# A change to a kernel

A Trainium2 kernel in Tile for eight cores. Each change is traced through the code before it is run; then its result is given, and at the end why.

## The inputs

From the reference program:

~~~python
kernel_name = 'mk_seq_preln_d1_jaxref_r4_aba6a8'
~~~

The reference program's inputs, by name, type and shape, before any split over the cores:

~~~text
L0_attn_x: bfloat16 [8, 1024, 256]
L0_attn_gamma: bfloat16 [256]
L0_attn_Wq: bfloat16 [256, 1024]
L0_attn_Wkv: bfloat16 [256, 2048]
L0_attn_W_bilinear: bfloat16 [16, 64, 64]
L0_attn_Wo: bfloat16 [1024, 256]
L0_ffn_ln1_g: bfloat16 [256]
L0_ffn_ln1_b: bfloat16 [256]
L0_ffn_w1: bfloat16 [1024, 256]
L0_ffn_b1: bfloat16 [1024]
L0_ffn_ln2_g: bfloat16 [1024]
L0_ffn_ln2_b: bfloat16 [1024]
L0_ffn_w2: bfloat16 [256, 1024]
L0_ffn_b2: bfloat16 [256]
~~~

## The kernel

This version passes the check below.

~~~python
import numpy as np
import concourse.bass as bass
import concourse.tile as tile
from concourse import mybir
FP32 = mybir.dt.float32
FP16 = mybir.dt.float16
BF16 = mybir.dt.bfloat16
ACT = mybir.ActivationFunctionType
ALU = mybir.AluOpType
AX = mybir.AxisListType
N = 1024
DIM = 256
NT = 8
NP = 8
EPS = 1e-5
def input_shard_spec():
    return {"L0_attn_x": (("core_a", "core_b", "hbm"), None, None)}
def _tables():
    d = 64
    theta = (1.0 / np.float32(10000.0) ** (np.arange(0, d, 2, dtype=np.float32) / np.float32(d))).astype(np.float32)
    fr = np.arange(N, dtype=np.float32)[:, None] * theta[None, :]
    emb = np.concatenate([fr, fr], axis=-1).astype(np.float32)
    c, s = np.cos(emb).T, np.sin(emb).T
    idx = np.arange(64)
    sgn = np.where(idx % 2 == 0, -1.0, 1.0)[:, None]
    cos2 = np.concatenate([c, c], 0)
    sin_signed = np.concatenate([s * sgn] * 2, 0)
    sin_partner = np.concatenate([s[idx ^ 1] * -sgn] * 2, 0)
    perm = (np.arange(128)[None, :] * 8 + np.arange(8)[:, None]).reshape(-1)
    tab = np.stack([cos2, sin_signed, sin_partner], 1)[:, :, perm].astype(np.float16)
    return tab
def kernel(tc, ins, outs):
    nc = tc.nc
    I = {k[3:]: v[tuple(slice(None) for _ in v.shape)] for k, v in ins.items()}
    out = outs[0]
    tab_np = _tables()
    tab_d = nc.inline_tensor(tab_np, name="rope_tab")
    eye_d = nc.inline_tensor(np.eye(128, dtype=np.float16), name="eye16")
    from contextlib import ExitStack
    with ExitStack() as st:
        cp = st.enter_context(tc.sbuf_pool(name="const", bufs=1))
        wp = st.enter_context(tc.sbuf_pool(name="work", bufs=2))
        dp = st.enter_context(tc.tile_pool(name="dram", bufs=1, space=bass.MemoryType.DRAM))
        psS = st.enter_context(tc.psum_pool(name="psS", bufs=3))
        psM = st.enter_context(tc.psum_pool(name="psM", bufs=2))
        evacs = []
        def late(f, *a, **k):
            evacs.append(lambda: f(*a, **k))
        evacs_v = []
        def late_v(f, *a, **k):
            evacs_v.append(lambda: f(*a, **k))
        def flush_v():
            for f in evacs_v:
                f()
            evacs_v.clear()
        def flush(both=True):
            if both:
                flush_v()
            for f in evacs:
                f()
            evacs.clear()
        qlive = set()
        qforce = [False]
        held = [0]
        used = [0]
        def mtile(shape, dt=FP32):
            return psM.tile(shape, dt, name="m", tag="m")
        ET = mybir.EngineType
        st.enter_context(tc.manual_schedule(engines={ET.PE, ET.DVE, ET.Activation, ET.Pool, ET.SP}))
        x_sb = cp.tile([128, NT, DIM], BF16, name="x_sb")
        xv = I["attn_x"][0].rearrange("(p t) d -> p t d", p=128)
        wq = cp.tile([128, 2, 1024], BF16, name="wq")
        wkv = cp.tile([128, 2, 2048], BF16, name="wkv")
        wkv_v = I["attn_Wkv"].rearrange("(c p) n -> p c n", p=128)
        ident = cp.tile([128, 128], FP16, name="ident")
        identb = cp.tile([128, 128], BF16, name="identb")
        vecs = cp.tile([128, 6, 2], BF16, name="vecs")
        tab = cp.tile([128, 3, 1024], FP16, name="tab")
        bd = cp.tile([128, NP, 128], BF16, name="bd")
        bdp = cp.tile([128, NP, 128], BF16, name="bdp")
        wo = cp.tile([128, 8, DIM], BF16, name="wo")
        b1f = cp.tile([128, 8], FP32, name="b1f")
        hv = cp.tile([128, 3, 8], BF16, name="hv")
        b2bc = cp.tile([128, DIM], BF16, name="b2bc")
        wt = wp.tile([128, 2, 8, DIM], BF16, name="g", tag="g", bufs=1)
        wz = wp.tile([128, 2, 8, DIM], BF16, name="gq", tag="gq", bufs=1)
        w1t = wt[:, 0].rearrange("p a b -> p (a b)")
        w2t = wt[:, 1].rearrange("p a b -> p (a b)")
        neg = wz[:, 0].rearrange("p a b -> p (a b)")
        nc.sync.dma_start(out=x_sb[:, 0:4], in_=xv[:, 0:4])
        nc.scalar.dma_start(out=x_sb[:, 4:8], in_=xv[:, 4:8])
        nc.gpsimd.dma_start(out=ident[:], in_=eye_d[:, :])
        nc.vector.memset(bd[:], 0.0)
        nc.vector.memset(bdp[:], 0.0)
        nc.gpsimd.dma_start(out=vecs[:, 0, :], in_=I["attn_gamma"].rearrange("(c p) -> p c", p=128), allow_slow_non_contiguous=True)
        nc.sync.dma_start(out=wkv[:, :, 0:1024], in_=wkv_v[:, :, 0:1024])
        nc.scalar.dma_start(out=wq[:], in_=I["attn_Wq"].rearrange("(c p) n -> p c n", p=128))
        nc.sync.dma_start(out=tab[:], in_=tab_d[:, :, :])
        W = I["attn_W_bilinear"]
        for par in range(2):
            o = 64 * par
            wv_ = W[par::2].rearrange("q d e -> d q e")
            (nc.sync if par else nc.scalar).dma_start(out=bd[o:o + 64, :, o:o + 64], in_=wv_)
            (nc.sync if par else nc.scalar).dma_start(out=bdp[o:o + 64:2, :, o:o + 64], in_=wv_[1::2])
            (nc.sync if par else nc.scalar).dma_start(out=bdp[o + 1:o + 64:2, :, o:o + 64], in_=wv_[0::2])
        def late_loads():
            nc.sync.dma_start_transpose(out=w1t.rearrange("p (a b) -> p a b", a=2), in_=I["ffn_w1"])
            nc.sync.dma_start_transpose(out=wt[:, 1], in_=I["ffn_w2"])
        def late_loads2():
            nc.gpsimd.dma_start(out=wkv[:, :, 1024:2048], in_=wkv_v[:, :, 1024:2048])
            nc.gpsimd.dma_start(out=hv[:, 1, :], in_=I["ffn_ln2_g"].rearrange("(c p) -> p c", p=128), allow_slow_non_contiguous=True)
            nc.gpsimd.dma_start(out=hv[:, 2, :], in_=I["ffn_ln2_b"].rearrange("(c p) -> p c", p=128), allow_slow_non_contiguous=True)
            nc.gpsimd.dma_start(out=vecs[:, 1, :], in_=I["ffn_ln1_g"].rearrange("(c p) -> p c", p=128), allow_slow_non_contiguous=True)
            nc.gpsimd.dma_start(out=vecs[:, 2, :], in_=I["ffn_ln1_b"].rearrange("(c p) -> p c", p=128), allow_slow_non_contiguous=True)
            nc.gpsimd.dma_start(out=hv[:, 0, :], in_=I["ffn_b1"].rearrange("(c p) -> p c", p=128), allow_slow_non_contiguous=True)
            nc.gpsimd.dma_start(out=b2bc[:], in_=I["ffn_b2"].partition_broadcast(128))
            nc.gpsimd.dma_start(out=wo[:], in_=I["attn_Wo"].rearrange("(c p) n -> p c n", p=128))
        st6 = cp.tile([128, NT, 6], FP32, name="st6")
        mv = cp.tile([128, NT, 2], FP32, name="mv")
        rr = cp.tile([128, NT], FP32, name="rr")
        xnT = cp.tile([128, 2, N], FP16, name="xnT")
        xh = cp.tile([128, NT, DIM], FP16, name="xh")
        gam = cp.tile([128, 2], FP32, name="gam")
        nc.gpsimd.tensor_copy(out=identb[:], in_=ident[:])
        mhalf = cp.tile([128, NT], FP32, name="mhalf")
        nc.gpsimd.memset(mhalf[:], -0.5)
        nc.gpsimd.tensor_copy(out=gam[:], in_=vecs[:, 0, :])
        def double_rstd(r, var, n):
            nc.gpsimd.tensor_scalar(out=r, in0=var, scalar1=1.0 + EPS, scalar2=EPS * EPS, op0=ALU.mult, op1=ALU.add)
            nc.gpsimd.tensor_tensor(out=r, in0=r, in1=mhalf[:, 0:n], op=ALU.pow)
        for h in range(2):
            for t in range(4 * h, 4 * h + 4):
                nc.vector.bn_stats(out=st6[:, t, :], in_=x_sb[:, t, :])
                nc.vector.bn_aggr(out=mv[:, t, :], in_=st6[:, t, :])
            double_rstd(rr[:, 4 * h:4 * h + 4], mv[:, 4 * h:4 * h + 4, 1], 4)
        for h in range(2):
            for t in range(4 * h, 4 * h + 4):
                nc.vector.tensor_scalar(out=xh[:, t, :], in0=x_sb[:, t, :], scalar1=mv[:, t, 0:1],
                                        scalar2=rr[:, t:t + 1], op0=ALU.subtract, op1=ALU.mult)
            for c in range(2):
                pt = mtile([128, 512], FP16)
                for i in range(4):
                    t = 4 * h + i
                    nc.tensor.transpose(out=pt[:, i * 128:(i + 1) * 128], in_=xh[:, t, c * 128:(c + 1) * 128], identity=ident[:])
                if c == 0:
                    nc.vector.tensor_scalar(out=xnT[:, c, h * 512:(h + 1) * 512], in0=pt[:], scalar1=gam[:, c:c + 1], scalar2=None, op0=ALU.mult)
                else:
                    nc.scalar.activation(out=xnT[:, c, h * 512:(h + 1) * 512], in_=pt[:], func=ACT.Copy, scale=gam[:, c:c + 1])
        kt = cp.tile([128, NP, N], FP16, name="kt")
        va = cp.tile([128, NT, 16, 65], FP16, name="va")
        qzt = cp.tile([128, NP, 2, 512], FP16, name="qz")
        qz = [qzt[:, p] for p in range(NP)]
        nc.gpsimd.memset(qzt[64:128, :, 0, :], 0.0)
        nc.gpsimd.memset(qzt[0:64, :, 1, :], 0.0)
        nc.gpsimd.memset(va[:, :, :, 64:65], 1.0)
        def g_k(p):
            kraw = wp.tile([128, N], FP16, name="kraw")
            for j in range(2):
                while held[0] or used[0]:
                    yield
                ps = mtile([128, 512])
                used[0] = 1
                for c in range(2):
                    nc.tensor.matmul(ps[:], wkv[:, c, p * 128:(p + 1) * 128], xnT[:, c, j * 512:(j + 1) * 512], start=c == 0, stop=c == 1)
                late(nc.scalar.copy, out=kraw[:, j * 512:(j + 1) * 512], in_=ps[:])
                yield
            kc = wp.tile([128, N], FP16, name="kc")
            ks = wp.tile([128, N], FP16, name="ks")
            for j in range(2):
                s = slice(j * 512, (j + 1) * 512)
                e = nc.vector if p == 0 else nc.gpsimd
                e.tensor_tensor(out=kc[:, s], in0=kraw[:, s], in1=tab[:, 0, s], op=ALU.mult)
                e.tensor_tensor(out=ks[:, s], in0=kraw[:, s], in1=tab[:, 2, s], op=ALU.mult)
            for _ in range(5):
                yield
            for j in range(2):
                while held[0] or used[0]:
                    yield
                ps = mtile([128, 512])
                used[0] = 1
                nc.tensor.matmul(ps[:], bd[:, p, :], kc[:, j * 512:(j + 1) * 512], start=True, stop=False)
                nc.tensor.matmul(ps[:], bdp[:, p, :], ks[:, j * 512:(j + 1) * 512], start=False, stop=True)
                if p > 0:
                    late(nc.scalar.mul, out=kt[:, p, j * 512:(j + 1) * 512], in_=ps[:], mul=0.125)
                else:
                    late_v(nc.vector.tensor_scalar, out=kt[:, p, j * 512:(j + 1) * 512], in0=ps[:], scalar1=0.125, scalar2=None, op0=ALU.mult)
                yield
        def g_v(p):
            for tb in range(2):
                while held[0] or used[0]:
                    yield
                ps = mtile([128, 4, 128])
                used[0] = 1
                for i in range(4):
                    t = tb * 4 + i
                    for c in range(2):
                        nc.tensor.matmul(ps[:, i, :], xnT[:, c, t * 128:(t + 1) * 128],
                                         wkv[:, c, 1024 + p * 128:1024 + (p + 1) * 128], start=c == 0, stop=c == 1)
                late(nc.scalar.copy, out=va[:, tb * 4:(tb + 1) * 4, 2 * p:2 * p + 2, 0:64],
                                         in_=ps[:].rearrange("p i (h d) -> p i h d", h=2))
                yield
        def g_q(p, half):
            o = half * 512
            while held[0] or used[0] or (len(qlive) >= 3 and not qforce[0]):
                yield
            qlive.add((p, half))
            ps = mtile([128, 512])
            used[0] = 1
            for c in range(2):
                nc.tensor.matmul(ps[:], wq[:, c, p * 128:(p + 1) * 128], xnT[:, c, o:o + 512], start=c == 0, stop=c == 1)
            qraw = wp.tile([128, 512], FP16, name="qraw", bufs=3)
            late(nc.scalar.copy, out=qraw[:], in_=ps[:])
            yield
            qsw = wp.tile([128, 512], FP16, name="qsw", bufs=3)
            nc.sync.dma_start(out=qsw[0:128:2, :], in_=qraw[1:128:2, :])
            nc.sync.dma_start(out=qsw[1:128:2, :], in_=qraw[0:128:2, :])
            qa = wp.tile([128, 512], FP16, name="qa", bufs=3)
            eq = nc.vector if (p, half) == (0, 0) else nc.gpsimd
            eq.tensor_tensor(out=qa[:], in0=qraw[:], in1=tab[:, 0, o:o + 512], op=ALU.mult)
            yield
            yield
            yield
            yield
            yield
            qb = wp.tile([128, 512], FP16, name="qb")
            eq.tensor_tensor(out=qb[:], in0=qsw[:], in1=tab[:, 1, o:o + 512], op=ALU.mult)
            if half:
                for par in range(2):
                    s = slice(64 * par, 64 * par + 64)
                    nc.gpsimd.tensor_tensor(out=qz[p][s, par, :], in0=qa[s, :], in1=qb[s, :], op=ALU.add)
            else:
                yield
                yield
                for par in range(2):
                    s = slice(64 * par, 64 * par + 64)
                    nc.vector.tensor_tensor(out=qz[p][s, par, :], in0=qa[s, :], in1=qb[s, :], op=ALU.add)
            qlive.discard((p, half))
            yield
        w1q = cp.tile([128, 2, 1024], BF16, name="w1q")
        gp = cp.tile([128, 8, 256], FP16, name="gp")
        g1s = cp.tile([128, 2, 2], FP32, name="g1s")
        dbc = cp.tile([128, DIM], FP32, name="dbc")
        sc = cp.tile([128, 8], FP32, name="sc")
        ones_bf = cp.tile([128, 1], BF16, name="ones_bf")
        ones16c = cp.tile([128, 1], FP16, name="ones16c")
        onesf = wp.tile([128, 256], FP32, name="onesf", tag="x1")
        ones16 = cp.tile([128, 128], FP16, name="ones16")
        ab = cp.tile([128, 2], FP32, name="ab")
        mn = cp.tile([128, 2], FP32, name="mn")
        g2f = cp.tile([128, 8, 1], FP32, name="g2f")
        def g_prep():
            nc.gpsimd.memset(ones_bf[:], 1.0 / 1024)
            nc.gpsimd.memset(ones16c[:], 1.0 / 1024)
            nc.gpsimd.memset(onesf[:], 1.0)
            nc.gpsimd.memset(ones16[:], 1.0 / 1024)
            nc.gpsimd.tensor_copy(out=b1f[:], in_=hv[:, 0, :])
            nc.gpsimd.tensor_copy(out=g2f[:, :, 0], in_=hv[:, 1, :])
            bb = wp.tile([128, 8, 128], BF16, name="bb", tag="aT")
            nc.gpsimd.tensor_copy(out=bb[:], in_=hv[:, 2, :].unsqueeze(2).to_broadcast([128, 8, 128]))
            while held[0] or used[0]:
                yield
            pm = mtile([128, 2])
            used[0] = 1
            held[0] = 1
            nc.tensor.matmul(pm[:], onesf[:, 0:128], ab[:], start=True, stop=True)
            yield
            nc.vector.tensor_scalar(out=mn[:], in0=pm[:], scalar1=1.0 / (1024 * 256), scalar2=EPS, op0=ALU.mult, op1=ALU.max)
            held[0] = 0
            nc.vector.reciprocal(out=sc[:, 0:2], in_=mn[:])
            nc.vector.reciprocal(out=sc[:, 2:4], in_=sc[:, 0:2])
            yield
            nc.gpsimd.tensor_scalar(out=sc[:, 4:5], in0=sc[:, 1:2], scalar1=sc[:, 1:2], scalar2=-1.0, op0=ALU.mult, op1=ALU.mult)
            nc.gpsimd.tensor_scalar(out=sc[:, 5:6], in0=sc[:, 4:5], scalar1=-EPS, scalar2=None, op0=ALU.mult)
            nc.gpsimd.tensor_scalar(out=g1s[:, 0, :], in0=vecs[:, 1, :], scalar1=sc[:, 2:3], scalar2=None, op0=ALU.mult)
            nc.gpsimd.tensor_scalar(out=g1s[:, 1, :], in0=vecs[:, 2, :], scalar1=sc[:, 2:3], scalar2=None, op0=ALU.mult)
            for src, dst, k in ((w2t, wz[:, 1].rearrange("p a b -> p (a b)"), 1),
                                (w1t, w1q[:].rearrange("p a b -> p (a b)"), 0)):
                nc.vector.tensor_scalar(out=neg, in0=src, scalar1=sc[:, k:k + 1], scalar2=-0.5, op0=ALU.mult, op1=ALU.is_lt)
                yield
                yield
                nc.vector.tensor_scalar(out=dst, in0=src, scalar1=sc[:, k:k + 1], scalar2=0.5, op0=ALU.mult, op1=ALU.is_gt)
                yield
                yield
                nc.vector.tensor_tensor(out=dst, in0=dst, in1=neg, op=ALU.subtract)
                yield
                yield
            w2q = wz[:, 1]
            g2 = xh
            for c in range(8):
                nc.gpsimd.tensor_scalar(out=g2[:, c, :], in0=w2q[:, c, :], scalar1=g2f[:, c, :], scalar2=None, op0=ALU.mult)
                yield
            yield
            while held[0] or used[0]:
                yield
            pc = mtile([128, DIM])
            used[0] = 1
            held[0] = 1
            for c in range(8):
                nc.tensor.matmul(pc[:], ones16[:], g2[:, c, :], start=c == 0, stop=c == 7)
            yield
            csum = wp.tile([128, DIM], FP16, name="csum", tag="qraw", bufs=3)
            nc.vector.tensor_copy(out=csum[:], in_=pc[:])
            held[0] = 0
            yield
            for c in range(8):
                nc.vector.tensor_tensor(out=gp[:, c, 0:DIM], in0=g2[:, c, :], in1=csum[:], op=ALU.subtract)
                if c % 2 == 1:
                    yield
            while held[0] or used[0]:
                yield
            pd = mtile([128, DIM])
            used[0] = 1
            held[0] = 1
            for c in range(8):
                nc.tensor.matmul(pd[:], bb[:, c, :], w2q[:, c, :], start=c == 0, stop=c == 7)
            yield
            nc.vector.scalar_tensor_tensor(out=dbc[:], in0=pd[:], scalar=sc[:, 3:4], in1=b2bc[:], op0=ALU.mult, op1=ALU.add)
            held[0] = 0
            yield
        SENDS = ((0, 2), (2, 4), (4, 5), (5, 6), (6, 7), (7, 8))
        every = [dp.tile([8, 128, t1 - t0, DIM], BF16, name=f"every{t0}") for t0, t1 in SENDS]
        obuf = cp.tile([128, NT, DIM], BF16, name="obuf")
        x1d = {}
        posted = set()
        out_ready = set()
        normed = set()
        def g_post(t, attn, hslot, hTt):
            aT = wp.tile([128, 8, 128], FP16, name="aT", tag="aT")
            nc.sync.dma_start_transpose(out=aT[:], in_=attn)
            for _ in range(8 if t in (4, 5) else 4):
                yield
            while held[0] or used[0]:
                yield
            py = mtile([128, DIM])
            held[0] = 1
            used[0] = 1
            for c in range(8):
                nc.tensor.matmul(py[:], aT[:, c, :], wo[:, c, :], start=c == 0, stop=False)
            nc.tensor.matmul(py[:], identb[:], x_sb[:, t, :], start=False, stop=True)
            yield
            x1 = wp.tile([128, DIM], FP32, name="x1")
            late(nc.scalar.copy, out=x1[:], in_=py[:])
            held[0] = 0
            yield
            yield
            s6 = wp.tile([128, 6], FP32, name="s6")
            m2 = wp.tile([128, 2], FP32, name="m2")
            r2 = wp.tile([128, 2], FP32, name="r2")
            nc.vector.bn_stats(out=s6[:], in_=x1[:])
            nc.vector.bn_aggr(out=m2[:], in_=s6[:])
            double_rstd(r2[:, 0:1], m2[:, 1:2], 1)
            nc.gpsimd.tensor_scalar(out=r2[:, 1:2], in0=m2[:, 0:1], scalar1=r2[:, 0:1], scalar2=-1.0, op0=ALU.mult, op1=ALU.mult)
            yield
            xd = wp.tile([128, DIM], FP32, name="xd", bufs=4)
            nc.gpsimd.tensor_tensor(out=xd[:], in0=x1[:], in1=dbc[:], op=ALU.add)
            x1d[t] = xd
            yield
            xh1 = wp.tile([128, DIM], FP16, name="xh1")
            late(nc.scalar.activation, out=xh1[:], in_=x1[:], func=ACT.Identity, scale=r2[:, 0:1], bias=r2[:, 1:2])
            yield
            while held[0] or used[0]:
                yield
            pt = mtile([128, 2, 128], FP16)
            used[0] = 1
            for c in range(2):
                nc.tensor.transpose(out=pt[:, c, :], in_=xh1[:, c * 128:(c + 1) * 128], identity=ident[:])
            for c in range(2):
                o = hTt[:, c, hslot * 128:(hslot + 1) * 128]
                late(nc.scalar.activation, out=o, in_=pt[:, c, :], func=ACT.Identity,
                     scale=g1s[:, 0, c:c + 1], bias=g1s[:, 1, c:c + 1])
            yield
            posted.add(t)
        def up1(o, hTs, hc):
            for c in range(2):
                nc.tensor.matmul(o, w1q[:, c, hc * 128:(hc + 1) * 128], hTs[:, c], start=c == 0, stop=c == 1)
        bursts = []
        def g_ffn(tiles, hTt):
            n = 128 * len(tiles)
            while not posted.issuperset(tiles):
                yield
            g = wp.tile([128, 8, 512], FP16, name="g", tag="g", bufs=1)
            gq = wp.tile([128, 8, 512], BF16, name="gq", tag="gq", bufs=1)
            def burst():
                for h in range(0, 8, 2):
                    S = psS.tile([128, N], FP32, name="S", tag="S")
                    for i in range(2):
                        up1(S[:, i * 512:i * 512 + n], hTt[:, :, 0:n], h + i)
                    for i in range(2):
                        hc = h + i
                        nc.scalar.activation(out=g[:, hc, 0:n], in_=S[:, i * 512:i * 512 + n], func=ACT.Gelu, bias=b1f[:, hc:hc + 1])
                        nc.gpsimd.tensor_tensor(out=gq[:, hc, 0:n], in0=g[:, hc, 0:n], in1=g[:, hc, 0:n], op=ALU.mult)
            bursts.append(burst)
            for _ in range(3 + len(tiles)):
                yield
            for i, t in enumerate(tiles):
                if i == 2:
                    for _ in range(8):
                        yield
                s = slice(i * 128, (i + 1) * 128)
                while held[0] or used[0]:
                    yield
                pq = mtile([128, 2])
                held[0] = 1
                used[0] = 1
                for hc in range(8):
                    nc.tensor.matmul(pq[:, 0:1], g[:, hc, s], ones16c[:], start=hc == 0, stop=hc == 7)
                for hc in range(8):
                    nc.tensor.matmul(pq[:, 1:2], gq[:, hc, s], ones_bf[:], start=hc == 0, stop=hc == 7)
                yield
                q = wp.tile([128, 4], FP32, name="q4", bufs=3)
                nc.scalar.copy(out=q[:, 0:2], in_=pq[:])
                held[0] = 0
                nc.gpsimd.tensor_tensor(out=q[:, 2:3], in0=q[:, 0:1], in1=q[:, 0:1], op=ALU.mult)
                nc.gpsimd.tensor_tensor(out=q[:, 2:3], in0=q[:, 2:3], in1=q[:, 1:2], op=ALU.subtract)
                nc.gpsimd.tensor_scalar(out=q[:, 1:2], in0=q[:, 2:3], scalar1=sc[:, 4:5], scalar2=sc[:, 5:6], op0=ALU.mult, op1=ALU.add)
                nc.gpsimd.tensor_tensor(out=q[:, 3:4], in0=q[:, 1:2], in1=mhalf[:, 0:1], op=ALU.pow)
                while held[0] or used[0]:
                    yield
                po = mtile([128, 256])
                held[0] = 1
                used[0] = 1
                for hc in range(8):
                    nc.tensor.matmul(po[:], g[:, hc, s], gp[:, hc, :], start=hc == 0, stop=hc == 7)
                yield
                nc.vector.scalar_tensor_tensor(out=obuf[:, t, :], in0=po[:], scalar=q[:, 3:4], in1=x1d[t][:], op0=ALU.mult, op1=ALU.add)
                held[0] = 0
                out_ready.add(t)
                yield
        attA = cp.tile([128, 4, 1024], FP16, name="attA")
        attB = cp.tile([128, 2, 1024], FP16, name="attB")
        attn = {4: attB[:, 0], 5: attB[:, 1]}
        for t in range(4):
            attn[t] = attA[:, t]
        attn[6], attn[7] = attA[:, 0], attA[:, 1]
        hA = cp.tile([128, 2, 512], FP16, name="hA")
        hB = cp.tile([128, 2, 512], FP16, name="hB")
        units = [(p, t) for p in range(NP) for t in range(4)] + [(p, t) for p in range(NP) for t in (4, 5)] + [(p, t) for t in (6, 7) for p in range(NP)]
        LAG = 4
        starts = {}
        deadline = {}
        def at(slot, gen, due=None):
            starts.setdefault(slot, []).append(gen)
            deadline[gen] = slot if due is None else due
        gk = {p: g_k(p) for p in range(NP)}
        gq_ = {(p, h): g_q(p, h) for p in range(NP) for h in range(2)}
        gv = {p: g_v(p) for p in range(NP)}
        for p in range(NP):
            b = 8 * p
            at(max(b - 18, 0), gk[p], b - 4)
            at(max(b - 20, 0), gq_[p, 0], b - 6)
            at(max(b - 6, 0), gv[p], b + 6)
            at(40 + 5 * p, gq_[p, 1], 50 + 4 * p)
        at(24, g_prep(), 0)
        for i in range(4):
            at(2 * LAG + 65 + 2 * i, g_post(i, attn[i], i, hA))
        at(80, g_ffn([0, 1, 2, 3], hA))
        for i in range(4, 6):
            at(105 + 3 * (i - 4), g_post(i, attn[i], i - 4, hB))
        post6 = g_post(6, attn[6], 2, hB)
        at(119, post6)
        Pt, PTs, Ss, Os = {}, {}, {}, {}
        def finish(g):
            if g in active:
                active.remove(g)
            used[0] = 0
            flush()
            qforce[0] = True
            for i in range(300):
                assert i < 200
                if next(g, 0) == 0:
                    break
                flush()
                used[0] = 0
                if i > 20:
                    for o in list(active):
                        if next(o, 0) == 0:
                            active.remove(o)
                        flush()
                        used[0] = 0
            qforce[0] = False
            flush()
        def qk(s):
            if s > 127 or s in qkd:
                return
            qkd.add(s)
            p, t = units[s // 2]
            if s % 2 == 0:
                finish(gk[p])
                finish(gq_[p, t // 4])
            par, tl = s % 2, t % 4
            S = psS.tile([128, N], FP32, name="S", tag="S")
            Ss[s] = S
            for j in range(2):
                nc.tensor.matmul(S[:, j * 512:(j + 1) * 512], qz[p][:, par, tl * 128:(tl + 1) * 128],
                                 kt[:, p, j * 512:(j + 1) * 512], start=True, stop=True)
        qkd = set()
        nms = {}
        def soft_max(s):
            nm = nms[s] = wp.tile([128, 1], FP32, name="nm", bufs=6)
            nc.vector.tensor_reduce(out=nm[:], in_=Ss[s][:], axis=AX.X, op=ALU.max, negate=True)
        def soft_exp(s):
            u, par = s // 2, s % 2
            if par == 0:
                Pt[u] = wp.tile([128, 2, N], FP16, name="P", tag="P", bufs=5)
            P, S = Pt[u], Ss.pop(s)
            nc.scalar.activation(out=P[:, par, :], in_=S[:], func=ACT.Exp, bias=nms.pop(s)[:, 0:1])
            if u == 63:
                return
            if par == 1:
                PTs[u] = wp.tile([128, 16, 128], FP16, name="PT", tag="PT", bufs=5)
                nc.sync.dma_start_transpose(out=PTs[u][:], in_=P[:].rearrange("p a n -> p (a n)"))
        def pv(s):
            u, par = s // 2, s % 2
            p, t = units[u]
            if u // 2 not in Os:
                Os[u // 2] = mtile([128, 2, 2, 65])
            PT, O = PTs[u], Os[u // 2]
            for c in range(8):
                nc.tensor.matmul(O[:, u % 2, par, :], PT[:, par * 8 + c, :], va[:, c, 2 * p + par, :], start=c == 0, stop=c == 7)
            if par == 1:
                PTs.pop(u)
        rcs = {}
        def norm_r(w):
            rcs[w] = wp.tile([128, 2, 2, 1], FP32, name="rc", bufs=3)
            nc.vector.reciprocal(out=rcs[w][:], in_=Os[w][:, :, :, 64:65])
        def norm_m(w):
            O = Os.pop(w)
            rc = rcs.pop(w)
            (p, t), (p2, t2) = units[2 * w], units[2 * w + 1]
            if t == t2:
                nc.vector.tensor_tensor(out=attn[t][:, p * 128:(p + 2) * 128].rearrange("p (a h d) -> p a h d", a=2, h=2),
                                        in0=O[:, :, :, 0:64], in1=rc[:].to_broadcast([128, 2, 2, 64]), op=ALU.mult)
            else:
                att, i = (attA, t) if t < 4 else (attB, t - 4)
                nc.vector.tensor_tensor(out=att[:, i:i + 2, p * 128:(p + 1) * 128].rearrange("p a (h d) -> p a h d", h=2),
                                        in0=O[:, :, :, 0:64], in1=rc[:].to_broadcast([128, 2, 2, 64]), op=ALU.mult)
            for v in (2 * w, 2 * w + 1):
                normed.add(units[v])
        active = []
        junk = wz[:, 1].rearrange("p a b -> p (a b)")
        def g_abs(k):
            nc.scalar.activation(out=junk, in_=wt[:, k].rearrange("p a b -> p (a b)"), func=ACT.Abs, accum_out=ab[:, k:k + 1])
            yield
        k0, q0 = gk[0], gq_[0, 0]
        def step(g):
            used[0] = 0
            next(g)
            flush()
        late_loads()
        step(q0)
        step(k0)
        step(k0)
        step(k0)
        step(q0)
        step(gq_[1, 0])
        step(gk[1])
        step(gk[1])
        late_loads2()
        step(g_abs(0))
        step(g_abs(1))
        step(k0)
        step(k0)
        step(k0)
        step(k0)
        for _ in range(5):
            step(q0)
        finish(q0)
        finish(k0)
        qk(0)
        qk(1)
        step(gk[1])
        step(gq_[1, 0])
        active.extend((gq_[1, 0], gk[1]))
        nextpv = [0]
        dues = []
        def slot(s):
            used[0] = 0
            soft_max(s)
            for w in dues:
                norm_r(w)
                norm_m(w)
            dues.clear()
            flush_v()
            burst = bursts.pop(0) if bursts else None
            if burst:
                soft_exp(s)
                burst()
            if nextpv[0] % 4 == 0:
                qk(s + 2)
            k = 0
            while nextpv[0] <= s - 2 * LAG or (k == 1 and s >= 114 and nextpv[0] <= s - 5 and nextpv[0] % 4):
                pv(nextpv[0])
                if nextpv[0] % 4 == 3:
                    dues.append(nextpv[0] // 4)
                nextpv[0] += 1
                k += 1
                if nextpv[0] % 4 == 0:
                    qk(s + 2)
            qk(s + 2)
            active.extend(g for g in starts.pop(s, []) if g not in active)
            for g in sorted(active, key=lambda g: deadline.get(g, 0)):
                try:
                    next(g)
                except StopIteration:
                    active.remove(g)
            if not burst:
                soft_exp(s)
            flush(False)
        ov = out.rearrange("b (p t) d -> b p t d", p=128)
        is0 = nc.sync.partition_id() == 0
        groups = [list(range(8))]
        def send(cc, sem, k):
            t0, t1 = SENDS[k]
            e = every[k]
            inc = cc.remote_dma_broadcast_einops(e[:].rearrange("r p t d -> r p (t d)"), obuf[:, t0:t1, :].rearrange("p t d -> p (t d)"),
                                                 remote_sem=sem, repeat="R p f -> S R p f")
            cc.wait_inc(sem, inc, acquire=[e[:]])
        is0g = nc.gpsimd.partition_id() == 0
        def store(k, r=slice(0, 8), eng=None):
            t0, t1 = SENDS[k]
            if eng is not None:
                eng.dma_start(out=ov[r, :, t0:t1, :], in_=every[k][r], cond=is0g)
                return
            nc.sync.dma_start(out=ov[r, :, t0:t1, :], in_=every[k][r], cond=is0)
        sent = 0
        hold = 0
        for s in range(128):
            if s >= hold and sent < 1 and out_ready.issuperset(range(2 * sent, 2 * sent + 2)):
                with tc.collective(replica_groups=groups, shared_outs=[every[sent][:]], sems=1) as cc:
                    send(cc, cc.sems[0], sent)
                sent += 1
                hold = s + 11
            slot(s)
        flush()
        assert not starts and sent == 1
        for g in list(active):
            if g is not post6:
                finish(g)
        def post_ln(t, py):
            x1 = wp.tile([128, DIM], FP32, name="x1")
            nc.vector.tensor_tensor(out=x1[:], in0=py, in1=x_sb[:, t, :], op=ALU.add)
            s6 = wp.tile([128, 6], FP32, name="s6")
            m2 = wp.tile([128, 2], FP32, name="m2")
            r2 = wp.tile([128, 1], FP32, name="r2")
            nc.vector.bn_stats(out=s6[:], in_=x1[:])
            nc.vector.bn_aggr(out=m2[:], in_=s6[:])
            double_rstd(r2[:], m2[:, 1:2], 1)
            return x1, m2, r2
        def post_xh(t, x1, m2, r2):
            xh1 = wp.tile([128, DIM], FP16, name="xh1")
            nc.vector.tensor_scalar(out=xh1[:], in0=x1[:], scalar1=m2[:, 0:1], scalar2=r2[:], op0=ALU.subtract, op1=ALU.mult)
            pt = mtile([128, 2, 128], FP16)
            for c in range(2):
                nc.tensor.transpose(out=pt[:, c, :], in_=xh1[:, c * 128:(c + 1) * 128], identity=ident[:])
            o = hB[:, :, (t - 4) * 128:(t - 3) * 128]
            nc.vector.tensor_scalar(out=o[:, 0], in0=pt[:, 0, :], scalar1=g1s[:, 0, 0:1], scalar2=g1s[:, 1, 0:1], op0=ALU.mult, op1=ALU.add)
            nc.scalar.activation(out=o[:, 1], in_=pt[:, 1, :], func=ACT.Identity, scale=g1s[:, 0, 1:2], bias=g1s[:, 1, 1:2])
        def post_xd(t, x1):
            xd = wp.tile([128, DIM], FP32, name="xd", bufs=4)
            nc.vector.tensor_tensor(out=xd[:], in0=x1[:], in1=dbc[:], op=ALU.add)
            x1d[t] = xd
        gt = wp.tile([128, 8, 512], FP16, name="g", tag="g", bufs=1)
        gqt = wp.tile([128, 8, 512], BF16, name="gq", tag="gq", bufs=1)
        def cols(t):
            return slice((t - 4) * 128, (t - 3) * 128)
        def ffn_up(t0, t1, part=None):
            n = (t1 - t0) * 128
            a = (t0 - 4) * 128
            k = 512 // n
            for h in range(0, 8, 2 * k) if part is None else (2 * k * part,):
                S = psS.tile([128, N], FP32, name="S", tag="S")
                for i in range(2 * k):
                    up1(S[:, i * n:(i + 1) * n], hB[:, :, a:a + n], h + i)
                for i in range(2 * k):
                    nc.scalar.activation(out=gt[:, h + i, a:a + n], in_=S[:, i * n:(i + 1) * n], func=ACT.Gelu, bias=b1f[:, h + i:h + i + 1])
        def ffn_sq(t0, t1, eng):
            a, b = (t0 - 4) * 128, (t1 - 4) * 128
            for h in range(2):
                v = slice(4 * h, 4 * h + 4)
                eng.tensor_tensor(out=gqt[:, v, a:b], in0=gt[:, v, a:b], in1=gt[:, v, a:b], op=ALU.mult)
        def ffn_down(t):
            W = psS.tile([128, N], FP32, name="S", tag="S")
            for hc in range(8):
                nc.tensor.matmul(W[:, 512:512 + DIM], gt[:, hc, cols(t)], gp[:, hc, :], start=hc == 0, stop=hc == 7)
            for hc in range(8):
                nc.tensor.matmul(W[:, 0:1], gt[:, hc, cols(t)], ones16c[:], start=hc == 0, stop=hc == 7)
            for hc in range(8):
                nc.tensor.matmul(W[:, 1:2], gqt[:, hc, cols(t)], ones_bf[:], start=hc == 0, stop=hc == 7)
            return W
        def ffn_scale(W):
            q = wp.tile([128, 4], FP32, name="q4", bufs=3)
            nc.vector.tensor_copy(out=q[:, 0:2], in_=W[:, 0:2])
            nc.vector.scalar_tensor_tensor(out=q[:, 2:3], in0=q[:, 0:1], scalar=q[:, 0:1], in1=q[:, 1:2], op0=ALU.mult, op1=ALU.subtract)
            nc.vector.tensor_scalar(out=q[:, 1:2], in0=q[:, 2:3], scalar1=sc[:, 4:5], scalar2=sc[:, 5:6], op0=ALU.mult, op1=ALU.add)
            nc.gpsimd.tensor_tensor(out=q[:, 3:4], in0=q[:, 1:2], in1=mhalf[:, 0:1], op=ALU.pow)
            return q
        def ffn_out(t, W, q):
            nc.vector.scalar_tensor_tensor(out=obuf[:, t, :], in0=W[:, 512:512 + DIM], scalar=q[:, 3:4], in1=x1d[t][:], op0=ALU.mult, op1=ALU.add)
        def norm(w):
            norm_r(w)
            norm_m(w)
        PTs[63] = wp.tile([128, 16, 128], FP16, name="PT", tag="PT", bufs=5)
        def pe_transpose(par):
            T = psS.tile([128, N], FP32, name="S", tag="S")[:, 0:512].bitcast(FP16).rearrange("p (c n) -> p c n", c=8)
            for c in range(8):
                nc.tensor.transpose(out=T[:, c, :], in_=Pt[63][:, par, c * 128:(c + 1) * 128], identity=ident[:])
            nc.vector.tensor_copy(out=PTs[63][:, 8 * par:8 * par + 8, :], in_=T)
        nc.scalar.activation(out=sc[:, 6:7], in_=sc[:, 0:1], func=ACT.Gelu)
        cc_ctx = tc.collective(replica_groups=groups, shared_outs=[e[:] for e in every[1:]], sems=5)
        with cc_ctx as cc:
            store(0)
            send(cc, cc.sems[4], 1)
            store(1)
            for w in dues:
                norm(w)
            for v in range(nextpv[0], 122):
                pv(v)
                if v % 4 == 3:
                    norm(v // 4)
            pe_transpose(0)
            ffn_up(4, 6, 0)
            pe_transpose(1)
            for v in range(max(nextpv[0], 122), 124):
                pv(v)
            norm(30)
            pv(126)
            pv(127)
            aT7 = wp.tile([128, 8, 128], FP16, name="aT", tag="aT")
            ffn_up(4, 6, 1)
            py7t = psS.tile([128, N], FP32, name="S", tag="S")
            py7 = py7t[:, 0:DIM]
            pt7 = py7t[:, 512:1024].bitcast(FP16).rearrange("p (c n) -> p c n", c=8)
            pv(124)
            pv(125)
            norm(31)
            for c in range(6):
                nc.tensor.transpose(out=pt7[:, c, :], in_=attn[7][:, c * 128:(c + 1) * 128], identity=ident[:])
            nc.vector.tensor_copy(out=aT7[:, 0:6, :], in_=pt7[:, 0:6, :])
            finish(post6)
            pt8 = mtile([128, 2, 128], FP16)
            for c in range(2):
                nc.tensor.transpose(out=pt8[:, c, :], in_=attn[7][:, 768 + c * 128:896 + c * 128], identity=ident[:])
            nc.vector.tensor_copy(out=aT7[:, 6:8, :], in_=pt8[:])
            for c in range(8):
                nc.tensor.matmul(py7, aT7[:, c, :], wo[:, c, :], start=c == 0, stop=c == 7)
            ffn_sq(4, 6, nc.vector)
            ln7 = post_ln(7, py7)
            W4 = ffn_down(4)
            ffn_up(6, 7)
            q4 = ffn_scale(W4)
            post_xh(7, *ln7)
            ffn_out(4, W4, q4)
            send(cc, cc.sems[0], 2)
            store(2)
            W5 = ffn_down(5)
            q5 = ffn_scale(W5)
            ffn_up(7, 8)
            ffn_sq(6, 7, nc.vector)
            ffn_out(5, W5, q5)
            send(cc, cc.sems[1], 3)
            store(3)
            W6 = ffn_down(6)
            post_xd(7, ln7[0])
            q6 = ffn_scale(W6)
            ffn_sq(7, 8, nc.vector)
            W7 = ffn_down(7)
            ffn_out(6, W6, q6)
            send(cc, cc.sems[2], 4)
            q7 = ffn_scale(W7)
            ffn_out(7, W7, q7)
            send(cc, cc.sems[3], 5)
            store(4)
            store(5)
~~~

## The check

Each version is built for the chip and then run in the instruction-level simulator with its race detector on. The run must end, and the outputs must be finite and agree with the reference within bounds. A version can fail by a data race, a semaphore race, a deadlock, NaN or inf, wrong values, a read of memory that it has not written, or a refusal by the build. The simulator fills memory that was never written with NaN and refuses most reads of bytes that still belong to an earlier tile. Tile gives a tile its slot at its first write; tiles of one tag take their slots in the order in which the code first writes them, while other ready work may be reordered; a deadlock over slots is found when the kernel is built. The race detector takes semaphore waits and drains, with what follows from them, as order. Queue order serves between TensorE's matmuls and transposes, except in the row-tile case below; on another engine it does not order a compute instruction's write after an earlier compute instruction's read, whatever the distance. It also counts as data races, when nothing orders them, two engines on one PSUM bank and 32-partition quadrant, reads included; two matmuls from different row tiles of one tiling mode into one bank and quadrant; and two Pool instructions in which different Q7 cores both read or both write the same 16 partitions, the cores being counted from each operand's start partition. A wait on an engine's compute instruction covers its earlier compute instructions. Most reads of SBUF or PSUM bytes last written under another tensor's name are refused, padding included.

## Change 1, to the kernel above

~~~diff
--- before.py
+++ after.py
@@ -455,9 +455,9 @@
             at(2 * LAG + 65 + 2 * i, g_post(i, attn[i], i, hA))
         at(80, g_ffn([0, 1, 2, 3], hA))
         for i in range(4, 6):
-            at(105 + 3 * (i - 4), g_post(i, attn[i], i - 4, hB))
+            at(107 + 3 * (i - 4), g_post(i, attn[i], i - 4, hB))
         post6 = g_post(6, attn[6], 2, hB)
-        at(119, post6)
+        at(121, post6)
         Pt, PTs, Ss, Os = {}, {}, {}, {}
         def finish(g):
             if g in active:
@@ -588,7 +588,7 @@
             if nextpv[0] % 4 == 0:
                 qk(s + 2)
             k = 0
-            while nextpv[0] <= s - 2 * LAG or (k == 1 and s >= 114 and nextpv[0] <= s - 5 and nextpv[0] % 4):
+            while nextpv[0] <= s - (10 if 92 <= s < 115 else 2 * LAG) or (k == 1 and s >= 114 and nextpv[0] <= s - 5 and nextpv[0] % 4):
                 pv(nextpv[0])
                 if nextpv[0] % 4 == 3:
                     dues.append(nextpv[0] // 4)
~~~

### Trace

1. The diff, in order.
 - Posts of tiles 4 and 5 start at slots 107 and 110 instead of 105 and 108. They touch `aT` (tag "aT"), `x1`, `xd`, the "m" PSUM tag and `hB`.
 - `post6` starts at 121 instead of 119, with the same buffers and `attA[:, 0]` as source.
 - The `pv` lag becomes 10 for slots 92 to 114. It touches `PTs` (tag "PT", 5 slots), the `Os` tiles in "m", and the slot at which each `norm_m` fills `attn`.

2. The `pv` loop by hand. Slot 91 ends with `pv(83)`, so `nextpv` is 84 and `dues` holds 20. Slots 92 and 93 have limits 82 and 83, so they issue nothing. Slot 94 issues 84, and slot 113 issues 103. At 114 the limit is 104: `pv(104)` gives k = 1, and 105 ≤ 109 with 105 % 4 = 1 adds `pv(105)`. At 115 the limit is 107: 106 and 107. At 116: 108, then 109. From there the old loop is reached again, since it too had `nextpv` = 108 entering 116. Slots 118, 120, 122, 124 and 126 issue two each, ending at `nextpv` = 120. The tail sees the same state.

3. Is a `PT` slot still needed when it is claimed again? `PTs[u]` is first written in slot 2u+1 and needs the slot of u-5, last read by `pv(2u-9)`. With lag 10, slot 2u+1 issues up to 2u-9, and the `while` loop stands before `if not burst: soft_exp(s)`. Five slots suffice exactly. At s = 115, `PT[57]` needs `pv(105)`, issued in 114.

4. The exception is a burst slot, where `soft_exp(s)` comes before `pv`. Posts 0 to 3 start at 73 to 79; uncontended, post 3 finishes around 90, so the burst falls at about 91 or a little later. At 93, `PT[46]` needs `pv(83)`, issued in 91. At an odd slot such as 95, `PT[47]` would need `pv(85)`, written later in that slot. Is this a cycle? The transpose waits on SP. PE goes through `up1` into `S` tiles, which ACT's `Gelu` frees; ACT does not wait on that transpose. `pv(85)` reads `PT[42]`, already loaded. Any Q work through `finish(gq_...)` ended with `qk(92)` at slot 90, so no SP swap stands between. The transpose is delayed, not deadlocked.

5. Does a post read `attn` before it is complete? Tiles 4 and 5 are units 32 to 47, whose last half is 95. `pv(95)` issues in slot 105, w = 23 is normalised at the start of 106, and the posts begin at 107 and 110. Without the shift, post 4 at 105 would have been too early. Tile 6 ends at half 111: `pv(111)` in 118, norm in 119, `post6` at 121. All writes precede the reads in program order.

6. `attA[:, 0]` is rewritten for tile 6 from w = 24, normalised in 110; post 0 read it at 73. That write-after-read order is tracked.

7. Can the O tile exhaust "m"? w = 26 completes in 115, is normalised at the start of 116, and `pv(108)` follows. One O plus one `held` or `used` tile fits two slots.

8. Do later posts collide with the tail? Post 4 spends yields 107 to 114 and may multiply at 115 or, behind `g_ffn` (deadline 80), 116. Post 5 ends near 125 to 127; any remainder is run by `finish(g)` before the tail. `post6` multiplies near 125, copies `x1` near 126 and continues in `finish(post6)`, after `norm(31)` and before `post_ln`. If it were still holding, the loop in `finish` advances other generators once i > 20.

9. Tags: `aT6` reuses the slot of `aT4`, read by its `py` near 116, before 121. `aT7` replaces `aT5`. `xd` for tiles 4 to 6 takes slots of tiles 0 to 2, whose readers in `g_ffn` are emitted earlier or completed by `finish`. `hB` for 4 and 5 is written before `ffn_up(4, 6, 0)`.

10. `assert not starts and sent == 1`: 121 is below 128, and `out_ready` gets tiles 0 and 1 near 102 to 106, so the first send still happens.

11. No new operand or engine use appears, and values are unchanged. The riskiest point is the exact five-deep `PT` reuse, closed by `pv` preceding `soft_exp(s)` in a normal slot and, in a burst slot, by PE and ACT not waiting on that transpose. The forecast is a pass.

Verdict before the run: it passes the check (chance of passing: 88 in 100).

### Result

The version passed the check.

## Why change 1 passed

A near version read memory that it had not written, or went out of bounds:

~~~text
concourse.bass_interp.WorkerFailure: Worker process crashed during simulation: 1 (exit code 1), 2 (exit code 1), 3 (exit code 1), 4 (exit code 1), 5 (exit code 1), 6 (exit code 1), 7 (exit code 1)
Worker 1 raised RuntimeError: Attempt to read data for sbuf tensor attB_228 (id: 45) accessed memory that's partially uninitialized
(The other workers' errors are in this exception's `raised`, and on stderr.)
~~~

From that version to this one:

~~~diff
--- before.py
+++ after.py
@@ -456,7 +456,7 @@
         at(80, g_ffn([0, 1, 2, 3], hA))
         for i in range(4, 6):
-            at(105 + 3 * (i - 4), g_post(i, attn[i], i - 4, hB))
+            at(107 + 3 * (i - 4), g_post(i, attn[i], i - 4, hB))
         post6 = g_post(6, attn[6], 2, hB)
-        at(119, post6)
+        at(121, post6)
         Pt, PTs, Ss, Os = {}, {}, {}, {}
         def finish(g):
@@ -589,5 +589,5 @@
                 qk(s + 2)
             k = 0
-            while nextpv[0] <= s - (10 if 92 <= s < 118 else 2 * LAG) or (k == 1 and s >= 114 and nextpv[0] <= s - 5 and nextpv[0] % 4):
+            while nextpv[0] <= s - (10 if 92 <= s < 115 else 2 * LAG) or (k == 1 and s >= 114 and nextpv[0] <= s - 5 and nextpv[0] % 4):
                 pv(nextpv[0])
                 if nextpv[0] % 4 == 3:
~~~

Nothing failed. The risk was a post transposing `attn[t]` before its last columns were written. With lag 10, `pv(95)` is issued in slot 105, and `norm_m(23)`, which writes columns 896 to 1023 of both `attB` rows, comes at the start of slot 106. `at(107 + 3 * (i - 4), ...)` puts the transposes of tiles 4 and 5 at 107 and 110, after that write.

The near version has the same lag here but starts tile 4 at 105. `g_post` issues `dma_start_transpose(out=aT[:], in_=attn)` in its first trip, one slot before the norm. The message names `attB` as partially uninitialized, which fits: units (0..6, 4) were written and (7, 4) was not. Tile 5, at 108, was already late enough. In the kernel before the change, lag 8 gave `pv(95)` in 103 and the norm in 104, ahead of 105.

By count, the near version also starts `post6` at 119 while `pv(111)` falls in 119 and its norm in 120; that would read old tile 0 data (not run as a separate case). Here `s < 115` brings `pv(111)` back to 118 and its norm to 119, before 121.

The rule comes from the code and the check: a read takes its data from writes earlier in program order, so the norm must be written first.

On a chip. No chip run of this version is shown, and a pass in the simulator leaves that open.

The trace in hindsight. The forecast was right. Step 5 decided it: `pv(95)` in 105, the norm in 106, posts at 107 and 110, with the remark that a post at 105 would have been too early, which is exactly the near version's fault. One slot in step 8 is wrong: by count `g_ffn` keeps `held` set through slots 115 and 116 for tile 3, so post 4 multiplies in 117, not 115 or 116; this is still before 121 and changes nothing. Step 4 rested on a guess: the burst slot was estimated, and how the build treats a `PT` claim whose release, `pv(85)`, is written later in the same slot is not printed. The pass shows that no deadlock arose on the actual slots, not that an odd burst slot from 95 on would be safe. The estimates of contended slots in steps 8 and 10 were likewise not exact, and the pass settles them only as far as the asserts and reads go.

To carry over. When a software-pipeline lag grows in a hand-scheduled loop, recount the slot of the last producer half and of its normalisation for each consumer with a fixed start slot, and compare with the consumer's first read. Recount also where the old lag resumes.
